# Gated cross-attention followed by a top-1 routed expert feed-forward network

A Trainium2 kernel in raw Bass, and a series of changes to it. Each change is traced through the code, then its result is given.

The attention phase runs 16 token tiles through `steps`, a software pipeline in which PE computes scores, transposes, value products and router logits, ACT exponentials and casts, DVE maxima and routing, and Pool the normalisation. Across both phases SP streams expert weights in 16 pieces through two `stage` buffers, and ACT (`high_of_piece`) and DVE (`low_of_piece`) split each piece into fp16 halves in `WALL`. After the attention phase DVE builds the tables `ptab`, `rtab`, `etab` and `qtab`, and padding rows are written to `rowbuf` behind each expert's tokens. The feed-forward phase runs 23 tiles through `fsteps`: SP loads rows from `rowbuf`, PE multiplies by the tile's expert, ACT applies Gelu, and Pool scatters the results to the output. Explicit semaphores order all engines: `w_in`, `w_hi` and `w_lo` for the weight pieces, `pads_ok` and `tabs_ok` for the tables, and the `s_` and `f_` semaphores for the two pipelines.

## The inputs

The reference program's inputs, by name, type and shape:

~~~text
x: float32 [2, 1024, 256]
ctx_1024: float32 [2, 77, 256]
fside_BxS2_0: float32 [2, 77]
g_xattn: float32 [1]
g_ffn: float32 [1]
L0_xattn_Wq: float32 [256, 1024]
L0_xattn_Wk: float32 [256, 1024]
L0_xattn_Wv: float32 [256, 1024]
L0_xattn_Wo: float32 [1024, 256]
L0_ffn_wr: float32 [256, 8]
L0_ffn_br: float32 [8]
L0_ffn_w1: float32 [8, 256, 1024]
L0_ffn_b1: float32 [8, 1024]
L0_ffn_w2: float32 [8, 1024, 256]
L0_ffn_b2: float32 [8, 256]
~~~

## The kernel

This version passes the check below. Parts that the changes do not touch are left out, as marked.

~~~python
import concourse.bass as bass
from concourse import mybir
from contextlib import ExitStack
F32 = mybir.dt.float32
F16 = mybir.dt.float16
BF16 = mybir.dt.bfloat16
I32 = mybir.dt.int32
U32 = mybir.dt.uint32
ALU = mybir.AluOpType
ACT = mybir.ActivationFunctionType
X_AXIS = mybir.AxisListType.X
P = 128
EPS = 1e-5
def gated_cross_attention_then_routed_ffn(nc, x, ctx_in, ind, g_attn, g_ffn, wq, wk, wv, wo,
                                          wr, br, w1, b1, w2, b2, out):
    B, NQ, D = x.shape
    KEYS = ctx_in.shape[1]
    HD = 64
    H = wq.shape[1] // HD
    NE, _, F = w1.shape
    DK = D // P
    FC = F // P
    PAIRS = H // 2
    HK = H * KEYS
    KC = -(-HK // P)
    HKP = KC * P
    T = B * NQ // P
    assert B == 2 and D == 256 and T == 16 and F == 1024 and NE == 8
    HPB = 512 // KEYS
    BANKS = [(h0, min(HPB, H - h0)) for h0 in range(0, H, HPB)]
    NB = len(BANKS)
    PPB = HPB // 2
    SC_A = 64.0
    SC_P = 1024.0
    SC_VW = 16.0
    SC_W1 = 64.0
    SC_W2 = 256.0
    NTOK = B * NQ
    CAP = NTOK + P
    NT = (NTOK + NE * (P - 1)) // P
    ROWS = 4
    RW = D + 4
    PAD_ID = 4095.0
    rowbuf = nc.dram_tensor("rowbuf", (NE * CAP + P, RW), F32, kind="Internal").ap()
    PK = 2 * KEYS
    spans = [[(a, c * P - a * PK) for a in range(PAIRS) if -P < c * P - a * PK < PK] for c in range(KC)]
    OFF = -min(o for chunk in spans for _, o in chunk)
    WID = OFF + P + max(o for chunk in spans for _, o in chunk)
    outf = out.rearrange("b n d -> (b n) d")
    FLAG = 5
    ctx = ExitStack()
    with ctx:
        def sb(name, shape, dt):
            return ctx.enter_context(nc.sbuf_tensor(name, shape, dt))
        def sem(name):
            return ctx.enter_context(nc.semaphore(name))
        WE = 2 * F
        WALL = sb("WALL", [P, NE, 4, WE], F16)
        wflat = WALL[:, :, :, :].rearrange("p e q n -> p (e q n)")
        EXP = 4 * WE
        def early(expert, n, off=0):
            a = expert * EXP + 2 * off
            return wflat[:, a:a + 2 * n].bitcast(F32)
        NBD = PAIRS * B * 2 * KEYS
# ... lines 65 to 141 left out
        GROUP = 4
        DIGITS = GROUP + 2
        QP = -(-(NT + FLAG) // GROUP)
# ... lines 145 to 148 left out
        sc1 = ctx.enter_context(nc.sbuf_tensor("padrow", [P, RW], F32))
        inner = ExitStack()
        def sbi(name, shape, dt):
            return inner.enter_context(nc.sbuf_tensor(name, shape, dt))
# ... lines 153 to 176 left out
        ps = [ctx.enter_context(nc.psum_tensor(f"ps{i}", [P, 512], F32)) for i in range(8)]
        S = ps[0:NB]
        PT = ps[3:6]
        O = ps[6]
        R = ps[7]
        RT, RS, RP = R[:, 0:D], R[:, D:D + NE], O[:, D:D + NE]
        CPB = 4
        PTB = [(c0, min(CPB, KC - c0)) for c0 in range(0, KC, CPB)]
# ... lines 185 to 219 left out
        s_pl = sem("s_pl")
        s_pv = sem("s_pv")
        s_x2 = sem("s_x2")
        s_bs = sem("s_bs")
# ... lines 224 to 247 left out
        pool_padded = sem("pool_padded")
        ld_b2 = sem("ld_b2")
        tab = sem("tab")
        tabs_ok = sem("tabs_ok")
        pads_ok = sem("pads_ok")
        n_ok = sem("n_ok")
        ld_ra = [sem("ld_ra0"), sem("ld_ra1")]
# ... lines 255 to 270 left out
        NCONSTS = 13
        def wait(eng, s, v):
            if not isinstance(v, int) or v > 0:
                eng.wait_ge(s, v)
        def wait_apart(eng, s, v):
            wait(eng, s, v)
            eng.sem_inc(passed, 1)
        LAG = 4
        PEEL = 8
        def steps(eng, body):
            for s in range(PEEL):
                body(s, s % ROWS)
            with eng.Fori(PEEL // ROWS, T // ROWS) as q:
                for r in range(ROWS):
                    body(ROWS * q + r, r)
            for s in range(T, T + LAG):
                body(s, s % ROWS)
        VWF = KC // 2
        VW_STEPS = {0: range(0, 3), 1: range(3, VWF)}
        def vw_parts(s):
            return [(B - 1, i, i, ps[6 + i % 2]) for i in VW_STEPS.get(s, ())] if isinstance(s, int) else []
        def vw_at(i, b):
            return [v[:, b, 2 * i:2 * i + 2, :].rearrange("p c d -> p (c d)") for v in (vwh, vwl)]
        def has(s, lag):
            return not isinstance(s, int) or 0 <= s - lag < T
        FPEEL = 12
        def fsteps(eng, body):
            for s in range(FPEEL):
                body(s, s % GROUP)
            with eng.Fori(FPEEL // GROUP, NT // GROUP) as q:
                for r in range(GROUP):
                    body(GROUP * q + r, r)
            for s in range(NT - NT % GROUP, NT + FLAG):
                body(s, s % GROUP)
        PAD_SPLIT = (3, 6)
        FIRST = 4
        def fhas(s, lag):
            return not isinstance(s, int) or 0 <= s - lag < NT
        NP = 2 * NE
        AT_STEP = {1: 0, 2: 1, 3: 2, 5: 3, 16: 4, 17: 5, 18: 6, 19: 7}
        LOW_AT = {2: (0, 0, 1), 3: (1, 0, 1), 4: (2, 0, 2), 5: (2, 1, 2), 6: (3, 0, 2), 7: (3, 1, 2)}
        BETWEEN = range(len(AT_STEP), len(AT_STEP) + 0)
        AT_FSTEP = {p - BETWEEN.stop + 3: p for p in range(BETWEEN.stop, NP)}
        assert max(AT_FSTEP) < FPEEL
        def load_piece(p):
            if p >= 2:
                nc.sync.wait_ge(w_hi, p - 1)
                nc.sync.wait_ge(w_lo, p - 1)
            if p % 2 == 0:
                src, dst = w1[p // 2].rearrange("(k p) n -> p k n", p=P), stage[:, 0, :].rearrange(
                    "p (k n) -> p k n", k=DK)
            else:
                src, dst = w2[p // 2].rearrange("(c p) d -> p c d", p=P), stage[:, 1, :].rearrange(
                    "p (c d) -> p c d", c=FC)
            nc.sync.dma_start(dst, src).then_inc(w_in[p % 2], 16)
        def halves(p):
            place = WALL[:, p // 2, 2 * (p % 2):2 * (p % 2) + 2, :].rearrange("p q n -> p (q n)")
            if p % 2 == 0:
                return place[:, 0:WE], place[:, WE:2 * WE], stage[:, 0, :]
            place = place.rearrange("p (c q d) -> p c q d", q=2, d=D)
            return place[:, :, 0, :], place[:, :, 1, :], stage[:, 1, :].rearrange("p (c d) -> p c d", d=D)
        def high_of_piece(p):
            nc.scalar.wait_ge(w_in[p % 2], 16 * (p // 2 + 1))
            hi, _, src = halves(p)
            nc.scalar.activation(hi, src, ACT.Copy, scale=(SC_W1, SC_W2)[p % 2]).then_inc(w_hi, 1)
        def low_of_piece(p, part=0, parts=1):
            nc.vector.wait_ge(w_hi, p + 1)
            hi, lo, src = halves(p)
            n = src.shape[1] // parts
            hi, lo, src = (v[:, part * n:(part + 1) * n] for v in (hi, lo, src))
            ins = nc.vector.scalar_tensor_tensor(lo, src, (SC_W1, SC_W2)[p % 2], hi, ALU.mult, ALU.subtract)
            if part == parts - 1:
                ins.then_inc(w_lo, 1)
        fills = [("ctxT", 0, "D")]
        fills += [("k", g, "D") for g in range(NB)]
        fills += [("wqT", g, "AD"[g % 2]) for g in range(4)]
        fills += [("b1", 0, "D")]
        fills += [("a", (b, k, g), "D") for b in range(B) for k in range(DK) for g in range(NB)]
        fills += [("v", g, "D") for g in range(NB)]
        fills += [("x", g, "D") for g in range(T // 2)]
        fills += [("vw", (b, i), "D") for b in range(B - 1) for i in range(KC // 2)]
# ... lines 352 to 358 left out
        for n, (kind, _, _) in enumerate(fills):
            if kind in ("a", "x", "vw"):
                his[n] = len(his) + 1
        of_kind = {}
        for n, (kind, arg, _) in enumerate(fills):
            of_kind.setdefault(kind, []).append(n)
        LN1_AT = (of_kind["a"][5], of_kind["a"][11])
        def emptied(eng, n):
            who, v = released[n]
            eng.wait_ge(act_out if who == "A" else dve_out, v)
        def all_emptied(eng, kind):
            for who in "AD":
                v = max([released[n][1] for n in of_kind[kind] if released[n][0] == who], default=0)
                if v:
                    eng.wait_ge(act_out if who == "A" else dve_out, v)
        @block.sync
        def _(sp):
            sp.dma_start(ctx_s[:, :, :], ctx_in.rearrange("b k d -> k b d")).then_inc(ld_ctx, 16)
            for i, g in enumerate((slice(0, PPB * P), slice(PPB * P, H * HD))):
                sp.dma_start(wk_s[:, :, g], wk.rearrange("(k p) n -> p k n", p=P)[:, :, g]).then_inc(ld_wk[i], 16)
            xv = x.rearrange("b (n p) d -> p n b d", p=P)
            xa = xall.rearrange("p (n b) d -> p n b d", b=B)
            sp.dma_start(wq_s, wq.rearrange("(k p) n -> p k n", p=P)).then_inc(ld_wq, 16)
            for i in range(2):
                for b in range(B):
                    sp.dma_start(xa[:, i * T // 4:(i + 1) * T // 4, b, :],
                                 xv[:, i * T // 4:(i + 1) * T // 4, b, :]).then_inc(ld_x[i], 16)
            sp.dma_start(wv_s, wv.rearrange("(k p) n -> p k n", p=P)).then_inc(ld_wv, 16)
            sp.dma_start(wo_s, wo.rearrange("(a p) d -> p a d", p=P)).then_inc(ld_wo, 16)
            sp.wait_ge(filled, len(fills))
            for p in range(BETWEEN.start):
                load_piece(p)
            sp.wait_ge(pad0, 1)
            sp.dma_start(rowbuf[NE * CAP:NE * CAP + P, :], sc1[:, :]).then_inc(padded, 16)
            sp.wait_ge(pads_ok, 1)
            with sp.Fori(0, PAD_SPLIT[0]) as e:
                r = sp.value_load(ptab[0:1, bass.ds(e, 1)], min_val=0, max_val=NE * CAP)
                sp.dma_start(rowbuf[bass.ds(r, P), :], sc1[:, :]).then_inc(padded, 16)
            for p in BETWEEN:
                load_piece(p)
            sp.wait_ge(padded, 16 * (PAD_SPLIT[1] + 1))
            sp.wait_ge(tabs_ok, 1)
            sp.wait_ge(pool_padded, 16 * (NE - PAD_SPLIT[1]))
            for i in range(ROWS):
                sp.wait_ge(row_free[i], 16 * (T // ROWS))
            def load_rows(t, buf, sems):
                r = sp.value_load(rtab[0:1, bass.ds(t, 1)], min_val=0, max_val=NE * CAP)
                sp.dma_start(buf, rowbuf[bass.ds(r, P), :]).then_inc(sems, 16)
            for t in range(FIRST):
                wait(sp, f_xn, t - 1)
                load_rows(t, ra[:, t % 2, :], ld_ra[t % 2])
            sp.wait_ge(s_pv, T)
            sp.dma_start(b2t[:, :, :].rearrange("p e d -> p (e d)"),
                         b2.rearrange("e d -> (e d)").unsqueeze(0).to_broadcast([P, NE * D])).then_inc(ld_b2, 16)
            for p in range(BETWEEN.stop, BETWEEN.stop + 2):
                load_piece(p)
            def fbody(s, quad):
                par = quad % 2
                if not isinstance(s, int) or FIRST <= s + 1 < NT:
                    wait(sp, f_xn, s)
                    load_rows(s + 1, ra[:, 1 - par, :], ld_ra[1 - par])
                if fhas(s, 4):
                    t = s - 4
                    wait(sp, f_yo, t - 1)
                    wait(sp, f_id, t - 1)
                    load_rows(t, rb[:, par, :], ld_rb[par])
                if isinstance(s, int) and s in AT_FSTEP and AT_FSTEP[s] + 2 < NP:
                    load_piece(AT_FSTEP[s] + 2)
            fsteps(sp, fbody)
        @block.gpsimd
        def _(pool):
            pool.memset(ident[:, :], 0.0).then_inc(const_id, 1)
            pool.memset(upper[:, :], 1.0).then_inc(const_id, 1)
            pool.memset(incl[:, :, :], 1.0).then_inc(const_id, 1)
            pool.wait_ge(const_id, 3)
            pool.affine_select(out=ident[:, :], in_=ident[:, :], compare_op=ALU.not_equal, fill=1.0,
                               base=0, pattern=[[-1, P]], channel_multiplier=1).then_inc(consts, 1)
            pool.affine_select(out=upper[:, :], in_=upper[:, :], compare_op=ALU.is_gt, fill=0.0,
                               base=0, pattern=[[1, P]], channel_multiplier=-1).then_inc(consts, 1)
            pool.affine_select(out=incl[:, :, :], in_=incl[:, :, :], compare_op=ALU.is_ge, fill=0.0,
# ... lines 439 to 467 left out
            def body(s, quad):
# ... lines 469 to 472 left out
                if has(s, 0):
                    pool.wait_ge(s_rz, s + 1)
                    pv = probs[:, par, 0:HK].rearrange("p (h k) -> p h k", h=H)
                    pool.tensor_tensor(pv, pv, rz[:, par, :].unsqueeze(2).to_broadcast([P, H, KEYS]),
                                       ALU.mult).then_inc(s_nm, 1)
                if has(s, 4):
# ... lines 479 to 481 left out
            steps(pool, body)
            pool.wait_ge(pads_ok, 2)
            for e in range(PAD_SPLIT[1], NE):
                pool.indirect_dma_start(rowbuf[:, :], bass.IndirectOffsetOnAxis(ppos[:, e:e + 1], 0),
                                        sc1[:, :], None).then_inc(pool_padded, 16)
            def fbody(s, quad):
                par = quad % 2
                if fhas(s, 2):
                    t = s - 2
                    pool.wait_ge(f_hh, t + 1)
                    wait(pool, f_y, t - 1)
                    pool.tensor_tensor(hl[:, par, :, :], hid[:, par, :, :], hh[:, par, :, :],
                                       ALU.subtract).then_inc(f_hl, 1)
                if fhas(s, 5):
                    pool.wait_ge(f_id, s - 5 + 1)
                    pool.wait_ge(f_yo, s - 5 + 1)
                    pool.sem_inc(passed, 1)
                    pool.indirect_dma_start(outf[:, :], bass.IndirectOffsetOnAxis(ids[:, 1 - par, :], 0),
                                            yo[:, 1 - par, :], None, bounds_check=NTOK - 1,
                                            oob_is_err=False).then_inc(f_sc[1 - par], 16)
# ... lines 502 to 505 left out
        def _(act):
            act.dma_start(gates[:, 0:1], g_attn.unsqueeze(0).to_broadcast([P, 1])).then_inc(ld_small, 16)
            act.dma_start(gates[:, 1:2], g_ffn.unsqueeze(0).to_broadcast([P, 1])).then_inc(ld_small, 16)
            act.dma_start(ind_b[:, :], ind.rearrange("b k -> (b k)").unsqueeze(0).to_broadcast([P, B * KEYS]))\
                .then_inc(ld_small, 16)
            act.dma_start(wr_s[:, :, :], wr.rearrange("(k p) e -> p k e", p=P)).then_inc(ld_small, 16)
            act.dma_start(br_b[:, :], br.unsqueeze(0).to_broadcast([P, NE])).then_inc(ld_small, 16)
            act.dma_start(b1r[:, :], b1.rearrange("e (c p) -> (e c) p", p=P)).then_inc(ld_b1, 16)
            act.wait_ge(ld_small, 80)
            act.activation(gates[:, 2:4], gates[:, 0:2], ACT.Tanh).then_inc(gate_ok, 1)
            for n, (kind, arg, who) in enumerate(fills):
                bank = ps[n % 8]
                if kind == "k" or kind == "v":
                    pass
                elif kind == "wqT" and who == "A":
                    act.wait_ge(filled, n + 1)
                    act.activation(wqT[:, 2 * arg:2 * arg + 2, :].rearrange("p a d -> p (a d)"),
# ... lines 523 to 544 left out
            def body(s, quad):
                par = quad % 2
                if has(s, 0):
                    wait(act, s_pt, NB * (s - 1))
                    wait(act, s_rz, s - 1)
                    for g, (h0, nh) in enumerate(BANKS):
                        act.wait_ge(s_nb, NB * s + g + 1)
                        for h in range(h0, h0 + nh):
                            ins = act.activation(probs[:, par, h * KEYS:(h + 1) * KEYS],
# ... lines 554 to 556 left out
                        ins.then_inc(s_ex, 1)
                        for b, i, n, bank in vw_parts(s)[g:(g + 1 if g < NB - 1 else VWF)]:
                            act.wait_ge(vw_full, n + 1)
                            act.activation(vw_at(i, b)[0], bank[:, :], ACT.Copy).then_inc(vw_hi, 1)
                if has(s, 2):
                    t = s - 2
                    wait(act, s_x2, t - 1)
                    bt = par
                    if isinstance(s, int):
                        src = x[bt, (t // 2) * P:(t // 2 + 1) * P, :]
                    else:
                        src = x[bt, bass.ds((t - bt) * (P // 2), P), :]
                    act.dma_start(xr[:, par, :], src).then_inc(ld_xr[par], 16)
                if has(s, 1):
                    t = s - 1
                    wait(act, s_pv, t - 1)
                    for g, (c0, n) in enumerate(PTB):
                        act.wait_ge(s_pt, NB * t + g + 1)
                        act.activation(pth[:, 1 - par, c0:c0 + n, :].rearrange("p c m -> p (c m)"),
                                       PT[g][:, 0:n * P], ACT.Copy, scale=SC_P).then_inc(s_ph, 1)
                if isinstance(s, int) and s in AT_STEP and s < T:
                    high_of_piece(AT_STEP[s])
                if has(s, 3):
                    act.wait_ge(s_t2, s - 3 + 1)
                    wait(act, s_ro, s - 3)
                    act.activation(xt2[:, :, :].rearrange("p k m -> p (k m)"), RT, ACT.Copy).then_inc(s_tc, 1)
                if isinstance(s, int) and s in AT_STEP and s >= T:
                    if s == T:
                        act.wait_ge(s_sc, NB * T)
                        act.wait_ge(s_pt, NB * T)
                    high_of_piece(AT_STEP[s])
            steps(act, body)
            act.wait_ge(pad0, 1)
            act.wait_ge(pads_ok, 1)
            with act.Fori(*PAD_SPLIT) as e:
                r = act.value_load(ptab[0:1, bass.ds(e, 1)], min_val=0, max_val=NE * CAP)
                act.dma_start(rowbuf[bass.ds(r, P), :], sc1[:, :]).then_inc(padded, 16)
            act.activation(gelu_at[:, :], nhalf[:, 0:1], ACT.Gelu)
            act.wait_ge(tabs_ok, 1)
            for p in BETWEEN:
                high_of_piece(p)
            def fbody(s, quad):
                par = quad % 2
                if fhas(s, 1):
                    t = s - 1
                    act.wait_ge(f_xt, t + 1)
                    wait(act, f_h, 2 * (t - 1))
                    act.activation(fxh[:, 1 - par, :, :].rearrange("p k m -> p (k m)"), ps[1 - par][:, 0:D],
                                   ACT.Copy).then_inc(f_xh, 1)
                if fhas(s, 2):
                    t = s - 2
                    e = act.value_load(etab[0:1, bass.ds(t, 1)], min_val=0, max_val=NE - 1)
                    wait(act, f_hl, t - 1)
                    for g in range(2):
                        act.wait_ge(f_h, 2 * t + g + 1)
                        for c in range(FC // 2):
                            cc = g * FC // 2 + c
                            ins = act.activation(hid[:, par, cc, :], ps[2 + 2 * par + g][:, c * P:(c + 1) * P],
                                                 ACT.Gelu, bias=b1c[:, bass.ds(e * FC + cc, 1)],
                                                 scale=1.0 / SC_W1)
                        ins.then_inc(f_ge, 1)
                if isinstance(s, int) and s in AT_FSTEP:
                    high_of_piece(AT_FSTEP[s])
            fsteps(act, fbody)
        @block.tensor
        def _(pe):
            pe.wait_ge(consts, NCONSTS)
            for n, (kind, arg, who) in enumerate(fills):
# ... lines 625 to 672 left out
                elif kind == "vw":
# ... lines 674 to 677 left out
                    for j in range(2):
                        chunk = spans[2 * a + j]
                        for i, (pair, o) in enumerate(chunk):
                            ins = pe.matmul(bank[:, j * D:(j + 1) * D], vb[b][:, pair, OFF + o:OFF + o + P],
                                            wo_s[:, pair, :], start=(i == 0), stop=(i == len(chunk) - 1))
                ins.then_inc(filled, 1)
            for n in range(len(fills) - 8, len(fills)):
                emptied(pe, n)
            def router(s):
                if has(s, 4):
                    t = s - 4
                    pe.wait_ge(s_tc, t + 1)
                    for k in range(DK):
                        ins = pe.matmul(RS, xt2[:, k, :], wr_s[:, k, :], start=(k == 0), stop=(k == DK - 1))
                    ins.then_inc(s_ro, 1)
            def body(s, quad):
# ... lines 694 to 696 left out
                if has(s, 0):
                    xs = bass.ds(s * P, P)
                    for g, (h0, nh) in enumerate(BANKS):
                        if g == NB - 1:
                            router(s)
                        cols = slice(h0 * KEYS, (h0 + nh) * KEYS)
                        wait(pe, s_ex, NB * (s - 1) + g + 1)
                        for k in range(DK):
                            for i, (l, r) in enumerate(((xth, ah), (xth, al), (xtl, ah))):
                                ins = pe.matmul(S[g][:, 0:nh * KEYS], l[:, k, xs], r[:, par, k, cols],
                                                start=(k == 0 and i == 0), stop=(k == DK - 1 and i == 2))
                        ins.then_inc(s_sc, 1)
                if has(s, 1):
                    t = s - 1
                    pe.wait_ge(s_nm, t + 1)
                    for g, (c0, n) in enumerate(PTB):
                        wait(pe, s_pl, NB * (t - 1) + g + 1)
                        for i in range(n):
                            c = c0 + i
                            ins = pe.transpose(PT[g][:, i * P:(i + 1) * P], probs[:, 1 - par, c * P:(c + 1) * P],
                                               ident[:, :])
                        ins.then_inc(s_pt, 1)
                for b, i, n, bank in vw_parts(s):
                    wait(pe, vw_lo, n - 1)
# ... lines 721 to 726 left out
                if has(s, 2):
# ... lines 728 to 732 left out
                    for g, (c0, n) in enumerate(PTB):
                        pe.wait_ge(s_pl, NB * t + g + 1)
                        for c in range(c0, c0 + n):
                            for i, (l, r) in enumerate(((pth, vwh), (pth, vwl), (ptl, vwh))):
                                ins = pe.matmul(O[:, 0:D], l[:, pb, c, :], r[:, pb, c, :],
                                                start=(c == 0 and i == 0), stop=(c == KC - 1 and i == 2))
                    ins.then_inc(s_pv, 1)
                if has(s, 4):
                    t = s - 4
# ... lines 742 to 752 left out
            pe.matmul(RP, ones[:, :], seen[:, :], start=True, stop=True).then_inc(n_ok, 1)
            pe.wait_ge(tabs_ok, 1)
            packed = [None]
            def part_of(e, at, n):
                return wflat[:, at:at + (NE - 1) * EXP + n][:, bass.ds(e * EXP, n)]
            def fbody(s, quad):
                par = quad % 2
                if quad == 0:
                    group = s // GROUP
                    packed[0] = pe.value_load(qtab[0:1, bass.ds(group, 1)], min_val=0,
                                              max_val=NE ** DIGITS - 1)
                def e_of(digit):
                    return packed[0] // NE ** digit % NE
                if fhas(s, 1):
                    t = s - 1
                    pe.wait_ge(f_xn, t + 1)
                    wait(pe, f_xl, t - 1)
                    for k in range(DK):
                        ins = pe.transpose(ps[1 - par][:, k * P:(k + 1) * P], xnf[:, 1 - par, k * P:(k + 1) * P],
                                           ident[:, :])
                    ins.then_inc(f_xt, 1)
                if fhas(s, 4):
                    t = s - 4
                    e_out = e_of(quad)
                    if isinstance(s, int) and s < FPEEL:
                        pe.wait_ge(w_lo, 2 * e_out + 2)
                    pe.wait_ge(f_hl, t + 1)
                    wait(pe, f_yo, t - 1)
                if fhas(s, 2):
                    t = s - 2
                    e_in = e_of(2 + quad)
                    if isinstance(s, int) and s < FPEEL:
                        pe.wait_ge(w_lo, 2 * e_in + 1)
                    pe.wait_ge(f_xl, t + 1)
                    wait(pe, f_ge, 2 * (t - 1))
                for c in range(FC):
                    if fhas(s, 2):
                        hb = ps[2 + 2 * par + c // (FC // 2)]
                        dst = hb[:, (c % (FC // 2)) * P:(c % (FC // 2) + 1) * P]
                        for k in range(DK):
                            for i, (q, r) in enumerate(((0, fxh), (0, fxl), (1, fxh))):
                                ins = pe.matmul(dst, part_of(e_in, q * WE + k * F + c * P, P),
                                                r[:, par, k, :],
                                                start=(k == 0 and i == 0), stop=(k == DK - 1 and i == 2))
                        if c % (FC // 2) == FC // 2 - 1:
                            ins.then_inc(f_h, 1)
                    if fhas(s, 4):
                        at = 2 * WE + c * 2 * D
                        wide = (ps[6 + par][:, :], hh[:, par, c, :], 2 * D)
                        narrow = (ps[6 + par][:, 0:D], hl[:, par, c, :], D)
                        for i, (dst, l, n) in enumerate((wide, narrow) if c < FC - 1 else (narrow, wide)):
                            ins = pe.matmul(dst, l, part_of(e_out, at, n), start=(c == 0 and i == 0),
                                            stop=(c == FC - 1 and i == 1))
                        if c == FC - 1:
                            ins.then_inc(f_y, 1)
                if isinstance(s, int) and s == FPEEL - 1:
                    pe.wait_ge(w_lo, NP)
            fsteps(pe, fbody)
        @block.vector
        def _(dve):
# ... lines 813 to 866 left out
            def statistics(half):
                h = slice(half * T // 2, (half + 1) * T // 2)
                dve.wait_ge(ld_x[half], 32)
                for t in range(h.start, h.stop):
                    dve.bn_stats(bst1[:, t, :], xall[:, t, :]).then_inc(ln1_st, 1)
                for t in range(h.start, h.stop):
                    dve.wait_ge(ln1_st, t + 1)
                    dve.bn_aggr(mv[:, t, :], bst1[:, t, :]).then_inc(ln1_mv, 1)
                dve.wait_ge(ln1_mv, h.stop)
                dve.tensor_scalar(rstd1[:, h], mv[:, h, 1], EPS, None, ALU.add).then_inc(ln1_ve, 1)
            def shift(half):
                h = slice(half * T // 2, (half + 1) * T // 2)
                dve.wait_ge(ln1_rs, half + 1)
                dve.scalar_tensor_tensor(nmr1[:, h], mv[:, h, 0], -1.0, rstd1[:, h], ALU.mult, ALU.mult)\
                    .then_inc(ln1_nr, 1)
# ... lines 882 to 898 left out
            def body(s, quad):
                par = quad % 2
                t3, t4, other, r3 = s - 3, s - 4, 1 - par, (quad + 1) % ROWS
                def largest(g):
                    h0, nh = BANKS[g]
                    dve.wait_ge(s_sc, NB * s + g + 1)
                    dve.tensor_reduce(mx[:, h0:h0 + nh],
                                      S[g][:, 0:nh * KEYS].rearrange("p (h k) -> p h k", k=KEYS),
                                      X_AXIS, ALU.max).then_inc(s_mx, 1)
                def negated(g):
                    h0, nh = BANKS[g]
                    dve.wait_ge(s_mx, NB * s + g + 1)
                    dve.tensor_scalar(nb[:, h0:h0 + nh], mx[:, h0:h0 + nh], -1.0 / SC_A, None, ALU.mult)\
                        .then_inc(s_nb, 1)
# ... lines 913 to 915 left out
                if has(s, 0):
                    for g in range(1, NB - 1):
                        largest(g)
                        negated(g)
                if has(s, 3):
                    dve.wait_ge(s_pv, t3 + 1)
                    dve.wait_ge(ld_xr[other], (t3 - other) * 8 + 16)
                    wait(dve, row_free[r3], (t3 - r3) * (16 // ROWS))
                    dve.scalar_tensor_tensor(row[:, r3, 0:D], O[:, 0:D], 1.0 / (SC_P * SC_VW), xr[:, other, :],
                                             ALU.mult, ALU.add).then_inc(s_x2, 1)
                if has(s, 0):
                    largest(NB - 1)
                if has(s, 4):
                    dve.wait_ge(s_ro, t4 + 1)
                    dve.tensor_tensor(sc8[:, :], RS, br_b[:, :], ALU.add).then_inc(s_sb, 1)
                if has(s, 0):
                    negated(NB - 1)
                if has(s, 4):
                    wait_apart(dve, s_sb, t4 + 1)
                    dve.max(top8[:, :], sc8[:, :]).then_inc(s_tp, 1)
                if has(s, 4):
                    wait_apart(dve, s_tp, t4 + 1)
# ... lines 938 to 957 left out
                if has(s, 3):
# ... lines 959 to 963 left out
                    dve.tensor_scalar(xn2[:, :], row[:, r3, 0:D], row[:, r3, D:D + 1], row[:, r3, D + 1:D + 2],
                                      ALU.mult, ALU.add).then_inc(s_xn, 1)
                if isinstance(s, int) and s in LOW_AT:
                    low_of_piece(*LOW_AT[s])
                for b, i, n, bank in vw_parts(s):
                    dve.wait_ge(vw_hi, n + 1)
                    hi, lo = vw_at(i, b)
                    dve.tensor_tensor(lo, bank[:, :], hi, ALU.subtract).then_inc(vw_lo, 1)
                if has(s, 0):
                    dve.wait_ge(s_ex, NB * (s + 1))
                    dve.reciprocal(rz[:, par, :], z[:, par, :]).then_inc(s_rz, 1)
                if has(s, 4):
# ... lines 976 to 978 left out
                    dve.tensor_tensor(seen[:, :], seen[:, :], onehot[:, :], ALU.add).then_inc(s_ct, 1)
                    dve.wait_ge(s_rk, t4 + 1)
                    dve.scalar_tensor_tensor(pos[:, quad, :], idxf[:, :], float(CAP), rank[:, :],
                                             ALU.mult, ALU.add).then_inc(s_po, 1)
                if has(s, 1):
                    t = s - 1
                    for g, (c0, n) in enumerate(PTB):
                        dve.wait_ge(s_ph, NB * t + g + 1)
                        dve.scalar_tensor_tensor(ptl[:, other, c0:c0 + n, :].rearrange("p c m -> p (c m)"),
                                                 PT[g][:, 0:n * P], SC_P,
                                                 pth[:, other, c0:c0 + n, :].rearrange("p c m -> p (c m)"),
                                                 ALU.mult, ALU.subtract).then_inc(s_pl, 1)
                if isinstance(s, int) and s - 1 in AT_STEP and T < s < T + LAG - 1:
                    low_of_piece(AT_STEP[s - 1])
            steps(dve, body)
            tabn = [0]
            def link(ins):
                tabn[0] += 1
                ins.then_inc(tab, 1)
                dve.wait_ge(tab, tabn[0])
            dve.wait_ge(n_ok, 1)
            v = lambda t, a, b: t[:, 0:a * b].rearrange("p (a b) -> p a b", a=a)
            dve.tensor_tensor(ptab[:, :], RP, ecap[:, :], ALU.add).then_inc(pads_ok, 1)
            dve.scalar_tensor_tensor(ppos[:, :], RP, lane[:, 0:1], ecap[:, :], ALU.add, ALU.add)\
                .then_inc(pads_ok, 1)
            link(dve.tensor_tensor(v(tA, NE, T), RP.unsqueeze(2).to_broadcast([P, NE, T]), k128[:, :, :],
                                   ALU.is_gt))
            link(dve.tensor_reduce(nt_e[:, :], v(tA, NE, T), X_AXIS, ALU.add))
            link(dve.tensor_tensor(v(tA, NE, NE), nt_e[:, :].unsqueeze(1).to_broadcast([P, NE, NE]),
                                   incl[:, :, :], ALU.mult))
            link(dve.tensor_reduce(cum_e[:, :], v(tA, NE, NE), X_AXIS, ALU.add))
            link(dve.tensor_tensor(v(tA, NT, NE), cum_e[:, :].unsqueeze(1).to_broadcast([P, NT, NE]),
                                   jrow[:, :, :], ALU.is_le))
            dve.tensor_reduce(ej[:, :], v(tA, NT, NE), X_AXIS, ALU.add)
            link(dve.tensor_tensor(v(tB, NT, NE), v(tA, NT, NE),
                                   nt_e[:, :].unsqueeze(1).to_broadcast([P, NT, NE]), ALU.mult))
            link(dve.tensor_reduce(sj[:, :], v(tB, NT, NE), X_AXIS, ALU.add))
            dve.tensor_scalar(vj[:, :], ej[:, :], float(NE), float(P), ALU.is_lt, ALU.mult)
            dve.tensor_scalar(epad[:, 4:4 + NT], ej[:, :], float(NE - 1), None, ALU.min)
            link(dve.tensor_tensor(kj[:, :], jrow[:, :, 0], sj[:, :], ALU.subtract))
            link(dve.tensor_tensor(kj[:, :], kj[:, :], vj[:, :], ALU.mult))
            dve.tensor_scalar(etab[:, :], ej[:, :], float(NE - 1), None, ALU.min)
            digit = lambda d: epad[:, d:d + GROUP * QP].rearrange("p (q g) -> p q g", g=GROUP)[:, :, 0]
            acc = digit(DIGITS - 1)
            for d in range(DIGITS - 2, -1, -1):
                to = qacc[:, d % 2, :] if d else qtab[:, :]
                link(dve.scalar_tensor_tensor(to, acc, float(NE), digit(d), ALU.mult, ALU.add))
                acc = to
            link(dve.scalar_tensor_tensor(rtab[:, :], ej[:, :], float(CAP), kj[:, :], ALU.mult, ALU.add))
            dve.memset(junk8[:, 0:1], 0.0).then_inc(tabs_ok, 1)
            for p in (AT_STEP[T + LAG - 2], AT_STEP[T + LAG - 1], *BETWEEN):
                low_of_piece(p)
            def fbody(s, quad):
                par = quad % 2
                if fhas(s, 0):
                    wait(dve, f_xt, s - 1)
                    dve.wait_ge(ld_ra[par], (s - par) * 8 + 16)
                    dve.tensor_scalar(xnf[:, par, :], ra[:, par, 0:D], ra[:, par, D:D + 1], ra[:, par, D + 1:D + 2],
                                      ALU.mult, ALU.add).then_inc(f_xn, 1)
                if fhas(s, 5):
                    t, other = s - 5, 1 - par
                    e = dve.value_load(etab[0:1, bass.ds(t, 1)], min_val=0, max_val=NE - 1)
                    dve.wait_ge(f_y, t + 1)
                    if isinstance(s, int) and t == 0:
                        dve.wait_ge(ld_b2, 16)
                    wait(dve, f_yo, t)
                    dve.scalar_tensor_tensor(yb[:, :], ps[6 + other][:, D:2 * D], 1.0 / SC_W2,
                                             b2t[:, :, :].rearrange("p e d -> p (e d)")[:, bass.ds(e * D, D)],
                                             ALU.mult, ALU.add).then_inc(f_t1, 1)
                    dve.wait_ge(ld_rb[other], (t - other) * 8 + 16)
                    wait(dve, f_sc[other], (t - other) * 8)
                    dve.tensor_copy(ids[:, other, :], rb[:, other, D + 2:D + 3]).then_inc(f_id, 1)
                    dve.wait_ge(f_t1, t + 1)
                    dve.scalar_tensor_tensor(yt[:, :], ps[6 + other][:, 0:D], 1.0 / SC_W2, yb[:, :],
                                             ALU.mult, ALU.add).then_inc(f_t2, 1)
                    dve.wait_ge(f_t2, t + 1)
                    dve.scalar_tensor_tensor(yo[:, other, :], yt[:, :], gates[:, 3:4], rb[:, other, 0:D],
                                             ALU.mult, ALU.add).then_inc(f_yo, 1)
                if fhas(s, 1):
                    t = s - 1
                    dve.wait_ge(f_xh, t + 1)
                    dve.tensor_tensor(fxl[:, 1 - par, :, :].rearrange("p k m -> p (k m)"), ps[1 - par][:, 0:D],
                                      fxh[:, 1 - par, :, :].rearrange("p k m -> p (k m)"),
                                      ALU.subtract).then_inc(f_xl, 1)
                if fhas(s, 2):
                    t = s - 2
                    dve.wait_ge(f_ge, 2 * (t + 1))
                    wait(dve, f_y, t - 1)
                    dve.tensor_copy(hh[:, par, :, :], hid[:, par, :, :]).then_inc(f_hh, 1)
                if isinstance(s, int) and s in AT_FSTEP:
                    low_of_piece(AT_FSTEP[s])
            fsteps(dve, fbody)
_INS = ['x', 'ctx_1024', 'fside_BxS2_0', 'g_xattn', 'g_ffn', 'L0_xattn_Wq', 'L0_xattn_Wk', 'L0_xattn_Wv',
        'L0_xattn_Wo', 'L0_ffn_wr', 'L0_ffn_br', 'L0_ffn_w1', 'L0_ffn_b1', 'L0_ffn_w2', 'L0_ffn_b2']
_OUTS = [((2, 1024, 256), 'float32')]
def kernel(**inputs):
    import numpy as _np
    import concourse.bacc as _bacc
    from concourse import mybir as _mybir
    from concourse.bass_utils import run_bass_kernel_spmd as _run
    nc = _bacc.Bacc("TRN2", target_bir_lowering=False, num_devices=1)
    arrays, args = {}, []
    for name in _INS:
        a = _np.ascontiguousarray(inputs[name])
        arrays[f"in_{name}_dram"] = a
        args.append(nc.dram_tensor(f"in_{name}_dram", a.shape, _mybir.dt.from_np(a.dtype), kind="ExternalInput").ap())
    for i, (shape, dtype) in enumerate(_OUTS):
        dt = _mybir.dt.from_np(_np.dtype(dtype))
        args.append(nc.dram_tensor(f"out_{i}_dram", shape, dt, kind="ExternalOutput").ap())
    gated_cross_attention_then_routed_ffn(nc, *args)
    r = _run(nc, [arrays], core_ids=[0])
    got = tuple(r.results[0][f"out_{i}_dram"] for i in range(len(_OUTS)))
    return got[0]
~~~

## The check

Each version is built for the chip and then run in the instruction-level simulator with its race detector on. The run must end, and the outputs must be finite and agree with the reference within bounds. A version can fail by a data race (a PSUM bank conflict among them), a semaphore race, a deadlock, NaN or inf, wrong values, a read of memory that it has not written, or a refusal by the build. The simulator fills memory that was never written with NaN and refuses most reads of bytes that still belong to an earlier tile.

## Change 1, to the kernel above

~~~diff
--- before.py
+++ after.py
@@ -587,7 +587,7 @@
                     high_of_piece(AT_STEP[s])
             steps(act, body)
             act.wait_ge(pad0, 1)
-            act.wait_ge(pads_ok, 1)
+            act.wait_ge(tabs_ok, 1)
             with act.Fori(*PAD_SPLIT) as e:
                 r = act.value_load(ptab[0:1, bass.ds(e, 1)], min_val=0, max_val=NE * CAP)
                 act.dma_start(rowbuf[bass.ds(r, P), :], sc1[:, :]).then_inc(padded, 16)
~~~

ACT now waits on `tabs_ok` instead of `pads_ok` before its `Fori` loop that reads `ptab` and writes padding rows from `sc1` into `rowbuf`. Two things are to be checked: whether DVE reaches its `tabs_ok` increment without needing anything ACT issues after that wait, and whether `tabs_ok` at 1 guarantees that the `ptab` write has landed before `value_load` reads it.

On DVE, the `ptab` operation carries the first `pads_ok` increment. From there to `dve.memset(junk8[:, 0:1], 0.0).then_inc(tabs_ok, 1)` the only waits are the 15 inside `link`, each on a `tab` increment carried by the DVE operation just issued. ACT increments nothing there. ACT's old wait already stood behind `pads_ok`, so DVE gets that far without ACT's later code. `low_of_piece(6)` and `low_of_piece(7)` follow the memset, and their high halves are made in ACT steps 18 and 19, ahead of the changed wait. DVE therefore reaches `tabs_ok` unaided.

One operation writes all of `ptab`. Between it and the memset stand `ppos`, 15 linked operations and 4 unlinked ones on the same in-order queue. The kernel above already trusts this order for `etab`, whose unlinked write has no semaphore of its own. So `ptab` has landed when `value_load` reads entries 3 to 5. SP's `padded` wait for 112 is met later, and no DVE line up to the memset depends on it.

Verdict: it passes the check.

Result: the version passed the check.

## Change 2, to the kernel above

~~~diff
--- before.py
+++ after.py
@@ -390,14 +390,13 @@
                 load_piece(p)
             sp.wait_ge(pad0, 1)
             sp.dma_start(rowbuf[NE * CAP:NE * CAP + P, :], sc1[:, :]).then_inc(padded, 16)
-            sp.wait_ge(pads_ok, 1)
+            sp.wait_ge(tabs_ok, 1)
             with sp.Fori(0, PAD_SPLIT[0]) as e:
                 r = sp.value_load(ptab[0:1, bass.ds(e, 1)], min_val=0, max_val=NE * CAP)
                 sp.dma_start(rowbuf[bass.ds(r, P), :], sc1[:, :]).then_inc(padded, 16)
             for p in BETWEEN:
                 load_piece(p)
             sp.wait_ge(padded, 16 * (PAD_SPLIT[1] + 1))
-            sp.wait_ge(tabs_ok, 1)
             sp.wait_ge(pool_padded, 16 * (NE - PAD_SPLIT[1]))
             for i in range(ROWS):
                 sp.wait_ge(row_free[i], 16 * (T // ROWS))
@@ -580,7 +579,7 @@
                     act.wait_ge(s_t2, s - 3 + 1)
                     wait(act, s_ro, s - 3)
                     act.activation(xt2[:, :, :].rearrange("p k m -> p (k m)"), RT, ACT.Copy).then_inc(s_tc, 1)
-                if isinstance(s, int) and s in AT_STEP and s >= T:
+                if isinstance(s, int) and s in AT_STEP and T <= s < T + LAG - 1:
                     if s == T:
                         act.wait_ge(s_sc, NB * T)
                         act.wait_ge(s_pt, NB * T)
@@ -591,6 +590,7 @@
             with act.Fori(*PAD_SPLIT) as e:
                 r = act.value_load(ptab[0:1, bass.ds(e, 1)], min_val=0, max_val=NE * CAP)
                 act.dma_start(rowbuf[bass.ds(r, P), :], sc1[:, :]).then_inc(padded, 16)
+            high_of_piece(AT_STEP[T + LAG - 1])
             act.activation(gelu_at[:, :], nhalf[:, 0:1], ACT.Gelu)
             act.wait_ge(tabs_ok, 1)
             for p in BETWEEN:
~~~

SP now waits on `tabs_ok` instead of `pads_ok` before its padding loop and drops the later `tabs_ok` wait, while ACT's last attention-phase `high_of_piece` moves behind its own padding loop. Two things are to be checked: whether DVE reaches `tabs_ok` without anything SP issues after that wait, and whether nothing ahead of the moved `high_of_piece` on any engine needs its `w_hi` increment.

Before the diff SP stopped at `pads_ok`, so DVE already got through `steps` and the `ptab` operation without anything SP issued later. Between `ptab` and the memset that increments `tabs_ok`, DVE waits only inside `link`, on 15 `tab` increments of its own operations. SP's padding writes, row loads, `b2t` load and later pieces increment none of these. DVE thus reaches `tabs_ok` with SP parked, and the one wait now stands ahead of both the `ptab` reads and the `rtab` reads in `load_rows`. Between the `ptab` operation and the memset DVE's in-order queue holds `ppos`, 15 linked operations and 4 unlinked ones, so `ptab` has landed by then.

The moved call is piece 7, the eighth `w_hi` increment; steps 16 to 18 keep pieces 4 to 6. It needs `w_in[1]` at 64, from `load_piece(7)`, which SP issues before its `tabs_ok` wait and which needs `w_hi` and `w_lo` at 6. Piece 5 supplies those in ACT step 17 and DVE step 18. The eighth increment is first wanted by `low_of_piece(7)`, behind the memset, and by `load_piece(9)`, behind four row loads. `pads_ok`, which ACT awaits ahead of the call, needs neither, so nothing ahead of the call depends on it.

Verdict: it passes the check.

Result: the version passed the check.

## Change 3, on top of change 2

~~~diff
--- before.py
+++ after.py
@@ -390,13 +390,14 @@
                 load_piece(p)
             sp.wait_ge(pad0, 1)
             sp.dma_start(rowbuf[NE * CAP:NE * CAP + P, :], sc1[:, :]).then_inc(padded, 16)
-            sp.wait_ge(tabs_ok, 1)
+            sp.wait_ge(pads_ok, 1)
             with sp.Fori(0, PAD_SPLIT[0]) as e:
                 r = sp.value_load(ptab[0:1, bass.ds(e, 1)], min_val=0, max_val=NE * CAP)
                 sp.dma_start(rowbuf[bass.ds(r, P), :], sc1[:, :]).then_inc(padded, 16)
             for p in BETWEEN:
                 load_piece(p)
             sp.wait_ge(padded, 16 * (PAD_SPLIT[1] + 1))
+            sp.wait_ge(tabs_ok, 1)
             sp.wait_ge(pool_padded, 16 * (NE - PAD_SPLIT[1]))
             for i in range(ROWS):
                 sp.wait_ge(row_free[i], 16 * (T // ROWS))
~~~

SP's wait before its padding loop goes back from `tabs_ok` to `pads_ok`, and a `tabs_ok` wait returns after the `padded` wait. Two things are to be checked: whether `pads_ok` at 1 guarantees that all `ptab` entries read by SP's `value_load` have been written, and whether every SP read of `rtab` in `load_rows` comes after the restored `tabs_ok` wait.

One DVE operation, `dve.tensor_tensor(ptab[:, :], RP, ecap[:, :], ALU.add).then_inc(pads_ok, 1)`, writes every column of `ptab`. The `ppos` operation behind it adds the second increment. The Trainium skill's page "PSUM — Partial Sum Buffer" states that an increment attached to an engine instruction fires on its completion. A `pads_ok` of 1 therefore means the whole of `ptab` is written, and SP's `value_load` of entries 0, 1 and 2 reads finished values.

`rtab` is written by the fifteenth `link`, whose `tab` wait ends before the memset that carries `tabs_ok` is issued. SP calls `load_rows` only in the `FIRST` loop and in `fbody`, both below the restored `sp.wait_ge(tabs_ok, 1)`, so every `rtab` read follows it. The `padded` wait in front of it asks for 112: one write of the spare block, three from SP's loop and three from ACT's. Between `steps` and its loop ACT waits only for `pad0` and `pads_ok`, so that count arrives without SP having passed `tabs_ok`. DVE waits for nothing from SP between its two semaphores, and no circle closes.

Verdict: it passes the check.

Result: the version passed the check.
